# A change to a kernel

A Trainium2 kernel in raw Bass. Each change is traced through the code before it is run; then its result is given, and at the end why.

## The inputs

The reference program's inputs, by name, type and shape:

~~~text
L0_attn_a_x: float32 [8, 256, 128]
L0_attn_a_Wq: float32 [128, 128]
L0_attn_a_Wk: float32 [128, 128]
L0_attn_a_Wv: float32 [128, 128]
L0_attn_a_Wo: float32 [128, 128]
L0_attn_b_w_qkv: float32 [128, 3072]
L0_attn_b_w_out: float32 [1024, 128]
L0_ffn_gate_w: float32 [8, 128]
L0_ffn_gate_b: float32 [8]
L0_ffn_w1: float32 [8, 256, 128]
L0_ffn_b1: float32 [8, 256]
L0_ffn_w3: float32 [8, 256, 128]
L0_ffn_b3: float32 [8, 256]
L0_ffn_w2: float32 [8, 128, 128]
L0_ffn_b2: float32 [8, 128]
L0_ffn_sw1: float32 [256, 128]
L0_ffn_sb1: float32 [256]
L0_ffn_sw3: float32 [256, 128]
L0_ffn_sb3: float32 [256]
L0_ffn_sw2: float32 [128, 128]
L0_ffn_sb2: float32 [128]
L1_attn_a_W_Q: float32 [128, 128]
L1_attn_a_W_K: float32 [128, 128]
L1_attn_a_W_V: float32 [128, 128]
L1_attn_a_W_O: float32 [128, 128]
L1_attn_b_W_up: float32 [128, 256]
L1_attn_b_b_up: float32 [256]
L1_attn_b_conv_w: float32 [128, 3]
L1_attn_b_conv_b: float32 [128]
L1_attn_b_W_delta: float32 [128, 128]
L1_attn_b_b_delta: float32 [128]
L1_attn_b_W_B: float32 [128, 64]
L1_attn_b_b_B: float32 [64]
L1_attn_b_W_C: float32 [128, 64]
L1_attn_b_b_C: float32 [64]
L1_attn_b_A_log: float32 [128, 64]
L1_attn_b_D_skip: float32 [128]
L1_attn_b_W_down: float32 [128, 128]
L1_attn_b_b_down: float32 [128]
L1_ffn_gate_w: float32 [32, 128]
L1_ffn_w_gate_up: float32 [32, 128, 128]
L1_ffn_w_down: float32 [32, 64, 128]
L1_ffn_shared_w_gate_up: float32 [128, 128]
L1_ffn_shared_w_down: float32 [64, 128]
~~~

## The kernel

This version passes the check below. Parts that the changes do not touch are left out, as marked.

~~~python
from contextlib import ExitStack
import concourse.bass as bass
from concourse import mybir
LAYERS = 8
PASSES = 4
ALU = mybir.AluOpType
ACT = mybir.ActivationFunctionType
AX_X = mybir.AxisListType.X
F32 = mybir.dt.float32
BF16 = mybir.dt.bfloat16
F32R = mybir.dt.float32r
P = 128
T = 512
NT = T // P
L = 256
NB = T // L
H = 16
DA = 8
DB = 64
# ... lines 20 to 142 left out
class Chain:
    def __init__(self, sem):
        self.sem, self.count = sem, 0
    def on(self, engine):
        def link(ins):
            self.count += 1
            ins.then_inc(self.sem, 1)
            engine.wait_ge(self.sem, self.count)
        return link
# ... lines 152 to 263 left out
def prepare_scalar(k, act, s, p, n):
# ... lines 265 to 270 left out
    if n == 1:
        act.wait_ge(s["n_var"], p + 1)
        k.table(act, "natural_log_exp_and_others")
        act.activation(k.sq[:], k.bank[7][:], ACT.Ln, bias=k.c("eps")).then_inc(s["n_ln"], 1)
        act.wait_ge(s["n_ln"], p + 1)
        act.activation(k.sq[:], k.sq[:], ACT.Exp, scale=-0.5).then_inc(s["n_rstd"], 1)
# ... lines 277 to 309 left out
def route_exp(act, s, p, buf):
    act.wait_ge(s["r_diff"], p + 1)
    act.activation(buf["exp"][:], buf["diff"][:], ACT.Exp).then_inc(s["r_exp"], 1)
def route_vector(k, dve, s, link, buf, p, n, experts, choices, bias, seg, cap):
# ... lines 314 to 327 left out
    if n == 1:
        dve.wait_ge(s["r_exp"], p + 1)
        link(dve.tensor_reduce(buf["sum"][:], buf["exp"][:], AX_X, ALU.add))
        link(dve.reciprocal(buf["sum"][:], buf["sum"][:]))
# ... lines 332 to 346 left out
    if n == 3:
# ... lines 348 to 350 left out
        if cap:
            link(dve.tensor_reduce(buf["sum"][:], cw, AX_X, ALU.add))
            link(dve.reciprocal(buf["sum"][:], buf["sum"][:]))
            link(dve.tensor_tensor(cw, cw, spread(buf["sum"][:], full, 2), ALU.mult))
    if n == 4:
        if cap:
            dve.wait_ge(s["r_count"], p + 1)
            link(dve.tensor_tensor(buf["rank"][:], logits, spread(buf["base"], full, 1), ALU.add))
            link(dve.tensor_scalar(buf["rank"][:], buf["rank"][:], float(CAP), None, ALU.is_le))
            link(dve.tensor_tensor(buf["base"], buf["base"], k.bank[7][:, NT * E:(NT + 1) * E], ALU.add))
            link(dve.tensor_tensor(cw, cw, buf["rank"][:], ALU.mult))
        link(dve.tensor_copy(part(0), buf["cw"][:]))
        link(dve.tensor_tensor(buf["rest"][:], buf["cw"][:], part(0), ALU.subtract))
        link(dve.tensor_copy(part(1), buf["rest"][:]))
        link(dve.tensor_tensor(buf["rest"][:], buf["rest"][:], part(1), ALU.subtract))
        dve.tensor_copy(part(2), buf["rest"][:]).then_inc(s["r_split"], 1)
    if n == 5:
        dve.wait_ge(s["r_turned"], p + 1)
        rows = 3 * W
        dve.tensor_copy(buf["rows"][0:rows, p % 2, :], k.bank[7][:].bitcast(BF16)[0:rows, 0:T]) \
            .then_inc(s["r_rows"], 1)
def route_buffers(sb, experts, width, base):
    full = [P, NT, experts]
    buf = {n: sb("r_" + n, full) for n in ("diff", "exp", "score", "over", "equal", "rank")}
    buf["best"] = sb("r_best", [P, NT, 8])
    buf["top"], buf["sum"] = sb("r_top", [P, NT]), sb("r_sum", [P, NT])
    buf["cw"], buf["rest"] = sb("r_cw", [P, NT, width]), sb("r_rest", [P, NT, width])
    buf["split"] = sb("r_split", [P, NT, 3 * width], BF16)
    buf["rows"] = sb("r_rows", [P, 2, T], BF16)
    buf["mask"] = sb("r_mask", full, BF16)
    buf["base"] = base
    return buf
def linear_attention(k, number):
    nc = k.nc
    G, N = 0, DA
    ALL = PASSES * N
    width, step = k.up_at[0][1], 4 * P
    cuts = [slice(at, at + step) for at in range(0, width, step)]
    s = k.semaphores("lin", ["q", "k", "links", "q_low", "k_low", "feat", "ksum", "prod", "den", "floor", "inv", "qn",
                             "v", "kv", "state", "weighted", "y", "done", "keep", "up_high", "up_low"] + PREP)
    w = lambda name: k.w(G, name)
    links = Chain(s["links"])
    home, sb = k.room(number)
    q, qn, kk = sb("lin_q", [P, T]), sb("lin_qn", [P, 2, T]), sb("lin_k", [P, 2, T])
    q_low, k_low = sb("lin_q_low", [P, T]), sb("lin_k_low", [P, T])
    ksum, prod, inv = sb("lin_ksum", [P, T]), sb("lin_prod", [P, T]), sb("lin_inv", [P, T])
    def tensor(pe, p, n):
        if n == 0:
            if p == 0:
                pe.wait_ge(k.loaded_first, 16)
            if p >= 1:
                pe.wait_ge(s["n_ln"], p)
            prepare_tensor(k, pe, s, p, 0)
        if n == 1:
            prepare_tensor(k, pe, s, p, 1)
        if n == 2:
            if p == 0:
                pe.wait_ge(k.w_loaded[G], 16)
            pe.wait_ge(s["n_out"], p + 1)
            if p >= 1:
                pe.wait_ge(s["feat"], 2 * p)
            pe.matmul(k.bank[3][:], w("wq"), k.xn[:, p % 2, :], start=True, stop=True).then_inc(s["q"], 1)
            pe.matmul(k.bank[4][:], w("wk"), k.xn[:, p % 2, :], start=True, stop=True).then_inc(s["k"], 1)
        if n == 5:
            if p == 0:
                pe.wait_ge(k.loaded, 16)
            pe.wait_ge(s["prod"], p + 1)
            if p >= 1:
                pe.wait_ge(s["floor"], p)
            pe.matmul(k.bank[5][:], k.c("heads"), prod[:], start=True, stop=True).then_inc(s["den"], 1)
    def scalar(act, p, n):
        link = links.on(act)
        if n == 0:
            if p == 0:
                act.wait_ge(k.loaded_first, 16)
            prepare_scalar(k, act, s, p, 0)
        if n == 1:
            prepare_scalar(k, act, s, p, 1)
        if n == 2:
            if p >= 1:
                act.wait_ge(s["feat"], 2 * p)
            act.wait_ge(s["q"], p + 1)
            link(act.activation(q_low[:], k.bank[3][:], ACT.Relu, scale=-1.0))
            act.activation(q_low[:], q_low[:], ACT.Exp, scale=-1.0).then_inc(s["q_low"], 1)
# ... lines 435 to 440 stand in the diff
        if n == 4:
            pool.wait_ge(s["ksum"], p + 1)
            pool.tensor_tensor(prod[:], ksum[:], q[:], ALU.mult).then_inc(s["prod"], 1)
        if n == 6:
            pool.wait_ge(s["inv"], p + 1)
            pool.tensor_tensor(qn[:, p % 2, :], q[:], inv[:], ALU.mult).then_inc(s["qn"], 1)
    def vector(dve, p, n):
        if n == 3:
            if p == 0:
                dve.wait_ge(k.loaded, 16)
                dve.tensor_copy(k.bank[2][:], k.c("keep")).then_inc(s["keep"], 1)
                dve.wait_ge(s["keep"], 1)
            dve.wait_ge(s["q_low"], p + 1)
            if p >= 1:
                dve.wait_ge(s["qn"], p)
            dve.scalar_tensor_tensor(q[:], k.bank[3][:], 0.0, q_low[:], ALU.max, ALU.add).then_inc(s["feat"], 1)
            dve.wait_ge(s["k_low"], p + 1)
            dve.scalar_tensor_tensor(kk[:, p % 2, :], k.bank[4][:], 0.0, k_low[:], ALU.max, ALU.add) \
                .then_inc(s["feat"], 1)
        if n == 4:
            dve.wait_ge(s["feat"], 2 * p + 2)
            dve.tensor_tensor_scan(ksum[:], k.bank[2][:], kk[:, p % 2, :], 0.0, ALU.mult, ALU.add) \
# ... lines 463 to 471 stand in the diff
        with nc.Block(no_gpsimd_drain=True) as block:
            programs(nxt, block, kv, state, weighted)
    def programs(nxt, block, kv, state, weighted):
        @block.sync
        def _(sp):
            k.zero_stale(sp, s)
        @block.tensor
        def _(pe):
            follow = Following(nxt.tensor, pe, nxt, "lin")
            def ahead(p, n):
                if p < PASSES:
                    tensor(pe, p, n)
                    return
                if n == 0:
                    pe.wait_ge(s["n_ln"], PASSES)
                follow.slot(n)
            def value(g):
                p, e = g // N, g % N
                pe.wait_ge(s["n_out"], p + 1)
                if g >= 2:
                    pe.wait_ge(s["kv"], g - 1)
                pe.matmul(k.bank[g % 2][:], w(f"wv{e}"), k.xn[:, p % 2, :], start=True, stop=True).then_inc(s["v"], 1)
            def project(g):
                p, e = g // N, g % N
                pe.wait_ge(s["weighted"], g + 1)
                if e == 0 and p >= 1:
                    pe.wait_ge(s["done"], p)
                pe.matmul(k.bank[6][:], w(f"wo{e}"), weighted[:, g % 2, :], start=(e == 0), stop=(e == N - 1)) \
                    .then_inc(s["y"], 1)
            value(0)
            value(1)
            for g in range(ALL):
                if g + 2 < ALL:
                    value(g + 2)
                ahead(g // N + 1, g % N)
                if g >= 1:
                    project(g - 1)
            project(ALL - 1)
            follow.rest()
        @block.scalar
        def _(act):
            follow = Following(nxt.scalar, act, nxt, "lin")
            act.wait_ge(k.up_loaded[0], 16)
# ... lines 515 to 520 stand in the diff
        @block.gpsimd
        def _(pool):
            follow = Following(nxt.gpsimd, pool, nxt, "lin")
            for g in range(ALL):
                p, e = g // N, g % N
                pool.wait_ge(s["state"], g + 1)
                if e == 0:
                    pool.wait_ge(s["qn"], p + 1)
                if g >= 2:
                    pool.wait_ge(s["y"], g - 1)
                pool.tensor_tensor(weighted[:, g % 2, :], state[:, g % 2, :], qn[:, p % 2, :], ALU.mult) \
                    .then_inc(s["weighted"], 1)
                if p + 1 < PASSES:
                    gpsimd(pool, p + 1, e)
                else:
                    follow.slot(e)
                if e in (2, 5, 7) and p < 3:
                    i = 3 * p + (2, 5, 7).index(e)
                    pool.wait_ge(s["up_high"], i + 1)
                    pool.tensor_tensor(k.up_low[0][:, cuts[i]], k.up_whole[0][:, cuts[i]],
                                       k.up_high[0][:, cuts[i]].bitcast(F32), ALU.subtract).then_inc(s["up_low"], 1)
            follow.rest()
        @block.vector
        def _(dve):
            follow = Following(nxt.vector, dve, nxt, "lin")
            def residual(p):
                dve.wait_ge(s["y"], N * (p + 1))
                dve.tensor_tensor(k.x[:, p, :], k.x[:, p, :], k.bank[6][:], ALU.add).then_inc(s["done"], 1)
            for g in range(ALL):
                p, e = g // N, g % N
                dve.wait_ge(s["v"], g + 1)
                dve.tensor_tensor(kv[:, g % 2, :], k.bank[g % 2][:], kk[:, p % 2, :], ALU.mult).then_inc(s["kv"], 1)
                dve.wait_ge(s["kv"], g + 1)
                if g >= 2:
                    dve.wait_ge(s["weighted"], g - 1)
                dve.tensor_tensor_scan(state[:, g % 2, :], k.bank[2][:], kv[:, g % 2, :], 0.0, ALU.mult, ALU.add) \
                    .then_inc(s["state"], 1)
                if p >= 1 and e == 1:
                    residual(p - 1)
                if p + 1 < PASSES:
                    vector(dve, p + 1, e)
                else:
                    follow.slot(e)
            residual(PASSES - 1)
            follow.rest()
    return Stage(s, home, N, {}, tensor, scalar, gpsimd, vector, run)
def biased_ffn(k, number):
    nc = k.nc
    G, N, W = 1, E0 + 1, E0 + 1
    CW = (4, 6)
    ALL = PASSES * N
    s = k.semaphores("ffn0", ["dve", "h", "cw", "h1", "h3", "gate", "linear", "tanh", "act", "down",
                              "cw_turned", "cw_rows", "summed", "done"] + PREP + ROUTE)
    w = lambda name: k.w(G, name)
    links = Chain(s["dve"])
    home, sb = k.room(number)
    buf = route_buffers(sb, E0, W, None)
    cwr = sb("ffn0_cwr", [P, 2, T])
    x_high, x_low = sb("ffn0_x_high", [P, 2, T], F32R), sb("ffn0_x_low", [P, 2, T], F32R)
    def tensor(pe, p, n):
        if n == 0:
            if p == 0:
                pe.wait_ge(k.loaded, 16)
                pe.wait_ge(k.half_loaded, 16)
                pe.wait_ge(k.w_loaded[G], 16)
            if p >= 1:
                pe.wait_ge(s["cw_rows"], p)
            prepare_tensor(k, pe, s, p, 0)
        if n == 1:
            prepare_tensor(k, pe, s, p, 1)
        if n == 4:
            route_logits(k, pe, s, p, G, E0)
        if n == 7:
            route_turn(k, pe, s, p, buf["split"])
        if n == 8:
            pe.wait_ge(s["r_rows"], p + 1)
            for j in range(NT):
                ins = pe.transpose(k.bank[7][0:W, j * P:(j + 1) * P], buf["cw"][:, j, :], k.c("ident"))
            ins.then_inc(s["cw_turned"], 1)
    def scalar(act, p, n):
        if n == 0:
            prepare_scalar(k, act, s, p, 0)
        if n == 2:
            prepare_scalar(k, act, s, p, 1)
        if n == 3:
            cut_scalar(k, act, s, p, x_high)
        if n == 5:
            route_exp(act, s, p, buf)
        if n == 8:
            act.wait_ge(s["cw_turned"], p + 1)
            act.activation(cwr[0:W, p % 2, :], k.bank[7][0:W, :], ACT.Copy).then_inc(s["cw_rows"], 1)
# ... lines 612 to 614 left out
    def vector(dve, p, n):
        link = links.on(dve)
# ... lines 617 to 634 left out
    def programs(nxt, block, s1, hg, hl, th, p1, a):
# ... lines 636 to 690 left out
        def _(act):
# ... lines 692 to 703 left out
            for g in range(ALL):
# ... lines 705 to 710 left out
                act.activation(th[:, g % 2, :], hg[:, g % 2, :], ACT.Tanh, scale=ALPHA / 2).then_inc(s["tanh"], 1)
# ... lines 712 to 734 left out
        def _(dve):
            link = links.on(dve)
# ... lines 737 to 771 left out
def rotary_attention(k, number):
# ... lines 773 to 779 left out
    s = k.semaphores("rot", ["proj", "roped", "q", "k", "km", "vm", "cleared", "scores", "max", "probs", "turned", "pt", "pv",
                             "links", "inv", "wide", "wide_t", "shares", "ot", "y", "done", "up_high", "up_low"] + PREP)
# ... lines 782 to 815 left out
    def scalar(act, p, n):
        if n == 6:
            prepare_scalar(k, act, s, p, 0)
        if n == 7:
            prepare_scalar(k, act, s, p, 1)
        if n == 13:
            act.wait_ge(s["proj"], 5 * p + 5)
            act.wait_ge(s["cleared"], 1)
            for c in range(4):
                heads = vm[:, p % 2].rearrange("p t (j c) x -> p t j c x", c=4)
                ins = act.activation(heads[:, :, :, c, c * DA:(c + 1) * DA],
                                     k.bank[7][:].rearrange("p (t j c e) -> p t j c e", t=NT, j=4, c=4)[:, :, :, c, :],
                                     ACT.Copy)
            ins.then_inc(s["vm"], 1)
# ... lines 830 to 854 left out
    def run(nxt):
# ... lines 856 to 858 left out
        den, inv = sb("rot_den", [P, 2, NT, H]), sb("rot_inv", [P, NT, H])
# ... lines 860 to 862 left out
        with nc.Block(no_gpsimd_drain=True) as block:
            programs(nxt, block, pin, pt, low, den, inv, wide, shares, ot)
    def programs(nxt, block, pin, pt, low, den, inv, wide, shares, ot):
# ... lines 866 to 953 left out
        def _(act):
# ... lines 955 to 958 left out
            for i in range(ALL):
# ... lines 960 to 963 left out
                if i % NS == 0 and p >= 2:
                    act.wait_ge(s["inv"], p - 1)
                for m in range(2):
                    for t in range(2):
                        head = 4 * (2 * jj + m) + c
                        ins = act.activation(pin[:, i % RING, m, tiles[t]], k.bank[2 * (i % 2) + m][:, tiles[t]], ACT.Exp,
# ... lines 970 to 981 left out
        def _(pool):
            follow = Following(nxt.gpsimd, pool, nxt, "rot")
            pool.wait_ge(k.up_loaded[1], 16)
            def widen(p):
                pool.wait_ge(s["inv"], p + 1)
                pool.tensor_copy(wide[:], spread(inv[:], [P, NT, H, DA], 3)).then_inc(s["wide"], 1)
# ... lines 988 to 1002 left out
        def _(dve):
# ... lines 1004 to 1009 left out
            def invert(p):
                dve.wait_ge(s["probs"], NS * (p + 1))
                if p >= 1:
                    dve.wait_ge(s["wide"], p)
                dve.reciprocal(inv[:], den[:, p % 2]).then_inc(s["inv"], 1)
# ... lines 1015 to 1023 left out
            for i in range(ALL + DEEP):
# ... lines 1025 to 1043 left out
                if p >= 1 and slot == 1:
                    invert(p - 1)
# ... lines 1046 to 1051 left out
def wide_attention(k, number):
# ... lines 1053 to 1094 left out
    def move(act, n):
# ... lines 1096 to 1099 left out
        act.activation(part[:, r, :], k.bank[7][:], ACT.Copy,
                       scale=float(DB) ** -0.5 if n % 2 == 0 else 1.0).then_inc(s["moved"], 1)
# ... lines 1102 to 1118 left out
    def scalar(act, p, n):
        if n in (0, 1):
            prepare_scalar(k, act, s, 0, n)
        if n in (3, 5):
            move(act, (n - 3) // 2)
# ... lines 1124 to 1136 left out
    def programs(nxt, block, pin, pt, low, den, rden, ot):
# ... lines 1138 to 1224 left out
        def _(act):
            follow = Following(nxt.scalar, act, nxt, "wide")
            move(act, 2)
            for i in range(ALL + 2):
# ... lines 1229 to 1231 left out
                if i < ALL:
# ... lines 1233 to 1235 left out
                    for m in range(2):
                        for t in range(2):
                            cols, n = slice(t * L, (t + 1) * L), 2 * m + t
                            ins = act.activation(pin[:, i % RING, m, cols], k.bank[2 * (i % 2) + m][:, cols], ACT.Exp,
# ... lines 1240 to 1271 left out
        def _(dve):
# ... lines 1273 to 1276 left out
            def invert(i):
                dve.wait_ge(s["probs"], i + 1)
                dve.reciprocal(rden[:, i % RING, :], den[:, i % RING, :]).then_inc(s["rden"], 1)
            for i in range(ALL + 2):
# ... lines 1281 to 1287 left out
                if 1 <= i <= ALL:
                    invert(i - 1)
# ... lines 1290 to 1305 left out
def capped_ffn(k, number):
# ... lines 1307 to 1314 left out
    links = Chain(s["dve"])
# ... lines 1316 to 1333 left out
    def scalar(act, p, n):
        if n == 0:
            prepare_scalar(k, act, s, p, 0)
        if n == 2:
            prepare_scalar(k, act, s, p, 1)
        if n == 4:
            cut_scalar(k, act, s, p, x_high)
        if n == 6:
            route_exp(act, s, p, buf)
# ... lines 1343 to 1345 left out
    def vector(dve, p, n):
        link = links.on(dve)
# ... lines 1348 to 1357 left out
    def programs(nxt, block, th, p1, a):
# ... lines 1359 to 1422 left out
        def _(act):
            follow = Following(nxt and nxt.scalar, act, nxt, "ffn1")
            k.table(act, "exp_and_others")
            for g in range(ALL):
# ... lines 1427 to 1430 left out
                act.activation(th[0:rows, i, :], k.bank[i][0:rows, :], ACT.Tanh, scale=0.5).then_inc(s["tanh"], 1)
# ... lines 1432 to 1492 left out
def state_space(k, number):
# ... lines 1494 to 1502 left out
    links, acts = Chain(s["dve"]), Chain(s["acts"])
# ... lines 1504 to 1551 left out
    def scalar(act, p, n):
        link = acts.on(act)
# ... lines 1554 to 1566 left out
        if n == 21:
            k.table(act, "exp_and_others")
            act.wait_ge(s["right_in"], p + 1)
            act.activation(gate[:, p % 2, :], right[:], ACT.Tanh, scale=0.5).then_inc(s["tanh_r"], 1)
            act.wait_ge(s["conv"], p + 1)
            act.activation(tc[:], conv[:], ACT.Tanh, scale=0.5).then_inc(s["tanh_c"], 1)
# ... lines 1573 to 1576 left out
        if n == 29:
# ... lines 1578 to 1580 left out
            act.activation(e[:], e[:], ACT.Exp, scale=-1.0).then_inc(s["e"], 1)
# ... lines 1582 to 1587 left out
        if n == 35:
            act.wait_ge(s["u"], p + 1)
            act.activation(ln[:], u[:], ACT.Ln).then_inc(s["ln"], 1)
# ... lines 1591 to 1610 left out
    def vector(dve, p, n):
        link = links.on(dve)
# ... lines 1613 to 1653 left out
    def programs(nxt, block, y, gated, dbx, h, hc):
# ... lines 1655 to 1707 left out
        def _(act):
            follow = Following(nxt.scalar, act, nxt, "ssm")
            act.activation(k.a_neg[:], w("a_log"), ACT.Exp).then_inc(s["a"], 1)
            act.wait_ge(s["a"], 2)
            for i in range(ALL):
                act.wait_ge(s["bc"], 2 * i + 1)
                spot_i = two(k.bank[DELTA[i % AHEAD]])[:, :, 1:]
                act.activation(spot_i, spot_i, ACT.Exp, scale=k.a_neg[:, i % NP:i % NP + 1]).then_inc(s["da"], 1)
# ... lines 1716 to 1737 left out
        def _(dve):
            link = links.on(dve)
# ... lines 1740 to 1808 left out
def kernel(**inputs):
# ... lines 1810 to 1830 left out
    scale = 1.0 / np.sqrt(np.float64(DA))
    cos, sin = np.cos(angle.astype(np.float64)), np.sin(angle.astype(np.float64)) * sign
    put(const, const_at[0], "cosq", cos * scale)
    put(const, const_at[0], "sinq", sin * scale)
# ... lines 1835 to 1945 left out
~~~

## The check

Each version is built for the chip and then run in the instruction-level simulator with its race detector on. The run must end, and the outputs must be finite and agree with the reference within bounds. A version can fail by a data race, a semaphore race, a deadlock, NaN or inf, wrong values, a read of memory that it has not written, or a refusal by the build. The simulator fills memory that was never written with NaN and refuses most reads of bytes that still belong to an earlier tile. The race detector takes semaphore waits and drains, with what follows from them, as order. Queue order serves between TensorE's matmuls and transposes, except in the row-tile case below; on another engine it does not order a compute instruction's write after an earlier compute instruction's read, whatever the distance. It also counts as data races, when nothing orders them, two engines on one PSUM bank and 32-partition quadrant, reads included; two matmuls from different row tiles of one tiling mode into one bank and quadrant; and two Pool instructions in which different Q7 cores both read or both write the same 16 partitions, the cores being counted from each operand's start partition. A wait on an engine's compute instruction covers its earlier compute instructions. Most reads of SBUF or PSUM bytes last written under another tensor's name are refused, padding included.

## Change 1, to the kernel above

~~~diff
--- before.py
+++ after.py
@@ -435,6 +435,13 @@
             act.wait_ge(s["k"], p + 1)
             link(act.activation(k_low[:], k.bank[4][:], ACT.Relu, scale=-1.0))
             act.activation(k_low[:], k_low[:], ACT.Exp, scale=-1.0).then_inc(s["k_low"], 1)
+        if n == 6:
+            invert(act, p)
+    def invert(act, p):
+        link = links.on(act)
+        act.wait_ge(s["floor"], p + 1)
+        link(act.activation(inv[:], inv[:], ACT.Ln))
+        act.activation(inv[:], inv[:], ACT.Exp, scale=-1.0).then_inc(s["inv"], 1)
     def gpsimd(pool, p, n):
         if n == 1:
             prepare_gpsimd(k, pool, s, p)
@@ -463,9 +470,9 @@
                 .then_inc(s["ksum"], 1)
         if n == 6:
             dve.wait_ge(s["den"], p + 1)
+            if p >= 1:
+                dve.wait_ge(s["qn"], p)
             dve.tensor_scalar(inv[:], k.bank[5][:], 1e-6, None, ALU.max).then_inc(s["floor"], 1)
-            dve.wait_ge(s["floor"], p + 1)
-            dve.reciprocal(inv[:], inv[:]).then_inc(s["inv"], 1)
     def run(nxt):
         kv, state = sb("lin_kv", [P, 2, T]), sb("lin_state", [P, 2, T])
         weighted = sb("lin_weighted", [P, 2, T])
@@ -515,6 +522,7 @@
             for p in range(1, PASSES):
                 for n in range(3):
                     scalar(act, p, n)
+                scalar(act, p, 6)
                 for cols in cuts[3 * p - 3:3 * p]:
                     act.activation(k.up_high[0][:, cols], k.up_whole[0][:, cols], ACT.Copy).then_inc(s["up_high"], 1)
             follow.rest()
~~~

### Trace

1. Diff by hunk.
 - `scalar` gains `if n == 6: invert(act, p)`. The new `invert` waits on `floor`, runs Ln then Exp in place on `inv` ([128, 512] fp32 SBUF), links through `s["links"]`, and increments `inv`.
 - `vector` n == 6 gains `dve.wait_ge(s["qn"], p)` for p >= 1, and loses the wait on `floor` and the reciprocal.
 - In `programs`, the scalar block gains `scalar(act, p, 6)` before the `up_high` copies.

2. Operands of `invert`. `inv` is fp32 SBUF, written by `tensor_scalar(inv[:], k.bank[5][:], 1e-6, None, ALU.max)`, so every input of Ln is at least 1e-6 and -ln stays below 13.9. Exp with scale -1 gives the reciprocal, at most about 1e6. `n == 1` selects `natural_log_exp_and_others`, and the Trainium skill's ScalarE page states that this set holds both functions. Bytes are written under the name `inv` before the read.

3. Ordering around `inv`. Was the removed DVE wait carrying something? It ordered the floor write before the reciprocal; now `act.wait_ge(s["floor"], p + 1)` does that across engines. Ln to Exp is ordered by `link`. Pool reads after `inv` >= p+1. The next floor write at pass p waits `qn` >= p, which is the completion of Pool's read of pass p-1, and that read follows the Exp. This closes.

4. `links` count. The printed uses of this chain in `linear_attention` are on ACT: `n == 2` links two Relus, and `invert` links one. Program order on that one queue equals count order, so each wait value is met by its own increments. PE's `floor` >= p before overwriting bank 5 still covers DVE's read of bank 5, because that read is in the instruction that increments `floor`.

5. Pass 0. `scalar(act, 0, 6)` must come from the stage before; the lines that call it are left out. Vector and Pool already have an n == 6 part for the same N = 8. No fault is shown here.

6. ACT order in `programs`. First trip, p = 1: `scalar(act, 1, 0)`, `(1, 1)`, `(1, 2)`, then `scalar(act, 1, 6)`, whose first instruction is a wait for `floor` >= 2. Only after it come the copies for `cuts[0:3]`, which raise `up_high` to 1, 2, 3. Who needs `up_high`, and is that before or after `floor` reaches 2?

7. Pool at g = 2: p = 0, e = 2. After the `weighted` product and `gpsimd(pool, 1, 2)`, the test `e in (2, 5, 7) and p < 3` holds, i = 0, so Pool runs `pool.wait_ge(s["up_high"], 1)`. The printed producer of that semaphore is the ACT copy placed after `invert(act, 1)`. Pool's queue cannot reach g = 3 or 4 until it is met.

8. Producer of `floor` = 2. DVE raises it in `vector(dve, 1, 6)`, called at g = 6, after `dve.wait_ge(s["den"], 2)`. `den` = 2 comes from PE's `tensor(pe, 1, 5)`, called by `ahead(1, 5)` at g = 5, after `pe.wait_ge(s["prod"], 2)`. `prod` = 2 comes from Pool's `gpsimd(pool, 1, 4)`, called at g = 4. That stands after the wait of step 7 in Pool's program.

9. Closing the loop: ACT waits for `floor` 2; DVE for `den` 2; PE for `prod` 2; Pool for `up_high` 1; ACT would supply that only past its wait. Could an earlier pass have raised `up_high`? The loop is `range(1, PASSES)` and the semaphore belongs to `lin`, so at p = 1 its value is 0. Could Pool run g = 4 early? The waits sit in one queue in program order. Before the change ACT went straight from `scalar(act, 1, 2)` to the copies, so Pool's wait at g = 2 was satisfiable.

10. Middle and last trips have the same shape: at p = 2 ACT would wait `floor` 3 while Pool at g = 10 waits `up_high` 4; at p = 3, `floor` 4 against `up_high` 7. These are never reached.

11. Weighing: data ordering, table and operands of the new arithmetic hold. The cycle ACT → DVE → PE → Pool → ACT in the first trip of ACT's loop in `programs` is independent of timing, so it is met on every schedule. The forecast is a deadlock.

Verdict before the run: it deadlocks (chance of passing: 3 in 100).

### Result

The version deadlocked.

~~~text
DeadlockException: Deadlock detected!
simulate(): machine quiescent with 21 timeline(s) still parked — deadlock:
  core 0 I-216: parked on SemWait { wait: SyncWait { sync_type: semaphore, id: 132, ant_name: Some("lin2_weighted"), wait_mode: sem_ge_imm, wait_value: Some(4), wait_reg: None }, receive_overhead_ns: 29 }
  core 0 I-422: parked on SemWait { wait: SyncWait { sync_type: semaphore, id: 126, ant_name: Some("lin2_floor"), wait_mode: sem_ge_imm, wait_value: Some(2), wait_reg: None }, receive_overhead_ns: 8 }
[cut]
~~~

## Trying a fix

Step 9 found it: `lin2_floor` at 2 is ACT's wait in `invert(act, 1)`, and `lin2_weighted` at 4 stays unmet while Pool sits at g = 2; the rest is cut. The `up_high` copies must precede `scalar(act, p, 6)`, since nothing in them needs `inv`.

~~~diff
--- before.py
+++ after.py
@@ -523,7 +523,7 @@
                 for n in range(3):
                     scalar(act, p, n)
-                scalar(act, p, 6)
                 for cols in cuts[3 * p - 3:3 * p]:
                     act.activation(k.up_high[0][:, cols], k.up_whole[0][:, cols], ACT.Copy).then_inc(s["up_high"], 1)
+                scalar(act, p, 6)
             follow.rest()
         @block.gpsimd
~~~

With the copies first, Pool passes g = 2, 5 and 7, `floor` reaches 2 at DVE's g = 6, and ACT then supplies `inv` before its next trip; later trips repeat this. Counts on `links` stay in queue order. What remains is the left-out pass 0 caller, whose table may lack Ln by slot 6, and the error of Ln and Exp against the bounds. Both seem smaller risks than the cured cycle. Chance of passing: 82 in 100.

The patched version passed the check.

The run confirms that the cycle is gone; the patch cures it and keeps the change, though not run on a chip. It gives up starting `invert` before the copies. "copies must precede" is false of two: `floor` 2 needs Pool past `up_high` 1 only. Pool does not pass g = 7 before `inv`: `gpsimd(pool, 1, 6)` waits for it. The table worry guessed at left-out lines, and the pass does not explain them.

## Why change 1 failed

Each engine's waits stand in program order, so a wait placed ahead of an increment makes everyone who needs that increment need the wait's producer too. The rule comes from the code. Before the change ACT went from `scalar(act, p, 2)` straight to the copies, with no wait on `floor` between. A chip would hang too (not run); the Trainium skill's hang page lists an unsatisfiable set of semaphore waits as a usual cause.

The trace in hindsight. The forecast is right, but step 9 is false where it has DVE waiting for `den` 2 and PE for `prod` 2: by the printed order both stop earlier, on `weighted` 4 (PE in `project(3)` at g = 4, DVE at g = 5), behind the same stop of Pool. Read as a chain of needs, steps 6 to 9 decided it. The calls recount at g = 2 (Pool), 4 (`prod`), 5 (`den`) and 6 (`floor`), as the trace has them, and so do the values `up_high` 4 (middle trip) and 7 (last trip). Step 5 rested on the left-out caller for pass 0; the patched version, which keeps `invert` and that caller, settles that doubt for this check, as it does the ordering of `inv` in step 3.

To carry over. When work with a new wait is inserted into an engine's program ahead of existing increments, list who waits for those increments and check whether the new wait depends on that waiter getting further.
